# A change to a kernel

A Trainium2 kernel in Tile. Each change is traced through the code before it is run; then its result is given, and at the end why.

## The inputs

The reference program's inputs, by name, type and shape:

~~~text
L0_attn_x: float32 [8, 512, 128]
L0_attn_Wqkv: float32 [384, 128]
L0_attn_Wo: float32 [128, 128]
L0_ffn_Wqkv: float32 [6, 128, 3072]
L0_ffn_q_scale: float32 [6, 64]
L0_ffn_k_scale: float32 [6, 64]
L0_ffn_Wo: float32 [6, 1024, 128]
L0_ffn_ln_g: float32 [6, 128]
L0_ffn_ln_b: float32 [6, 128]
L0_ffn_W1: float32 [6, 128, 682]
L0_ffn_b1: float32 [6, 682]
L0_ffn_W2: float32 [6, 341, 128]
L0_ffn_b2: float32 [6, 128]
~~~

## The kernel

This version passes the check below.

~~~python
import math
from contextlib import ExitStack
import concourse.bass as bass
import concourse.tile as tile
from concourse import mybir
from concourse._compat import with_exitstack
from concourse.masks import make_identity
F32 = mybir.dt.float32
BF16 = mybir.dt.bfloat16
AF = mybir.ActivationFunctionType
ALU = mybir.AluOpType
AX = mybir.AxisListType
PSUM = bass.MemoryType.PSUM
P = 128
N = 512
NT = N // P
D = 128
H = 16
Q = 32
DH = D // H
NUM_ITER = 4
STJ_EPS = 1e-6
FAR = 1e18
DHL = 64
INNER = H * DHL
NPAIR = H // 2
WIN = 32
QB = 64
KB = QB + WIN
NQ = N // QB
HH = H // 2
HC = HH * DHL
NEG = -1e30
QK_SCALE = 8.0
LNSC = 2.0**20
DI = int(D * 4 * 2 / 3)
CH = [(c, min(P, DI - c)) for c in range(0, DI, P)]
NCH = len(CH)
@with_exitstack
def tile_kernel(
    ctx: ExitStack,
    tc: tile.TileContext,
    x: bass.AP,
    a_wqkv: bass.AP,
    a_wo: bass.AP,
    f_wqkv: bass.AP,
    f_qs: bass.AP,
    f_ks: bass.AP,
    f_wo: bass.AP,
    f_g: bass.AP,
    f_b: bass.AP,
    f_w1: bass.AP,
    f_b1: bass.AP,
    f_w2: bass.AP,
    f_b2: bass.AP,
    rot: bass.AP,
    out: bass.AP,
):
    nc = tc.nc
    NB = x.shape[0]
    DEPTH = f_wqkv.shape[0]
    const = ctx.enter_context(tc.tile_pool(name="const", bufs=1))
    ident = const.tile([P, P], F32, name="ident")
    make_identity(nc, ident)
    ident_h = const.tile([P, P], BF16, name="ident_h")
    nc.gpsimd.tensor_copy(ident_h, ident)
    eps_ln = const.tile([P, 1], F32, name="eps_ln")
    nc.gpsimd.memset(eps_ln, 1e-5)
    dram = ctx.enter_context(tc.tile_pool(name="dram", bufs=1, space=bass.MemoryType.DRAM))
    x2 = [dram.tile([N, D], F32, name=f"x2{b}") for b in range(NB)]
    xT = const.tile([P, NB, N], F32, name="xT")
    nc.scalar.preload_act_table_set("natural_log_exp_and_others")
    def normalized_T(pool, ppool, xb, dst):
        st = pool.tile([P, NT, 6], F32, name="st")
        mv = pool.tile([P, NT, 2], F32, name="mv")
        for c in range(NT):
            nc.vector.bn_stats(st[:, c, :], xb[:, c, :])
            nc.vector.bn_aggr(mv[:, c, :], st[:, c, :])
        rstd = pool.tile([P, NT], F32, name="rstd")
        nc.scalar.activation(rstd, mv[:, :, 1], AF.Ln, bias=eps_ln)
        nc.scalar.activation(rstd, rstd, AF.Exp, scale=-0.5)
        xn = pool.tile([P, NT, D], F32, name="xn", bufs=1)
        pt = ppool.tile([P, N], F32, name="pt", tag="misc")
        for c in range(NT):
            nc.vector.tensor_scalar(
                xn[:, c, :], xb[:, c, :], mv[:, c, 0:1], rstd[:, c : c + 1],
                ALU.subtract, ALU.mult,
            )
            nc.tensor.transpose(pt[:, c * P : (c + 1) * P], xn[:, c, :], ident)
        nc.scalar.copy(dst, pt)
    with ExitStack() as c1:
        k1 = c1.enter_context(tc.tile_pool(name="k1", bufs=1))
        bt = c1.enter_context(tc.tile_pool(name="bt", bufs=2))
        sp = c1.enter_context(tc.tile_pool(name="sp", bufs=1))
        dp = c1.enter_context(tc.tile_pool(name="dp", bufs=2))
        tr = c1.enter_context(tc.tile_pool(name="tr", bufs=2))
        sm = c1.enter_context(tc.tile_pool(name="sm", bufs=4))
        ps_s = c1.enter_context(tc.tile_pool(name="ps_s", bufs=4, space=PSUM))
        ps_t = c1.enter_context(tc.tile_pool(name="ps_t", bufs=2, space=PSUM))
        ps_m = c1.enter_context(tc.tile_pool(name="ps_m", bufs=1, space=PSUM))
        ps_o = c1.enter_context(tc.tile_pool(name="ps_o", bufs=1, space=PSUM))
        jmask = k1.tile([P, 4], F32, name="jmask")
        nc.gpsimd.memset(jmask, 1.0 / math.sqrt(DH))
        jm4 = k1.tile([P, 4, 4], F32, name="jm4")
        nc.gpsimd.memset(jm4, 0.0)
        for g in range(4):
            for j in range(4):
                nc.gpsimd.affine_select(
                    out=jm4[:, g, j : j + 1], in_=jmask[:, j : j + 1],
                    pattern=[[0, 1]], base=-(32 * g + 8 * j), channel_multiplier=1,
                    compare_op=ALU.is_ge, fill=0.0,
                )
                nc.gpsimd.affine_select(
                    out=jm4[:, g, j : j + 1], in_=jm4[:, g, j : j + 1],
                    pattern=[[0, 1]], base=32 * g + 8 * j + 7, channel_multiplier=-1,
                    compare_op=ALU.is_ge, fill=0.0,
                )
        nc.vector.tensor_reduce(
            jmask, jm4.rearrange("p g j -> p j g"), axis=AX.X, op=ALU.max
        )
        tri = k1.tile([P, Q], F32, name="tri")
        nc.gpsimd.memset(tri, 1.0)
        for g in range(3, -1, -1):
            for cols, fill in ((-1, 0.0), (0, 1.0))[: 2 if g else 1]:
                nc.gpsimd.affine_select(
                    out=tri, in_=tri, pattern=[[cols, Q]], base=-Q * g, channel_multiplier=1,
                    compare_op=ALU.is_ge, fill=fill,
                )
        far = k1.tile([P, N], F32, name="far")
        nc.gpsimd.memset(far, 0.0)
        nc.vector.tensor_scalar(far[:, N - Q : N], tri, 1.0, -FAR, ALU.subtract, ALU.mult)
        w_in = tr.tile([P, 4, D], F32, name="w_in", tag="dT")
        nc.sync.dma_start(w_in[:, 0:3, :], a_wqkv.rearrange("(c p) d -> p c d", p=P))
        nc.sync.dma_start(w_in[:, 3, :], a_wo)
        wT = k1.tile([P, 4, D], F32, name="wT")
        pw = ps_m.tile([P, N], F32, name="pw", tag="misc")
        for c in range(4):
            nc.tensor.transpose(pw[:, c * P : (c + 1) * P], w_in[:, c, :], ident)
        nc.scalar.copy(wT.rearrange("p c d -> p (c d)"), pw)
        xs = []
        def load_x():
            if len(xs) < NB:
                xb = bt.tile([P, NT, D], F32, name="xb", bufs=3)
                nc.sync.dma_start(xb, x[len(xs)].rearrange("(c p) d -> p c d", p=P))
                xs.append(xb)
        load_x()
        def project(b):
            load_x()
            xnT = bt.tile([P, N], F32, name="xnT", bufs=1)
            normalized_T(bt, ps_m, xs[b], xnT)
            qj = bt.tile([P, 4, N], F32, name="qj", bufs=1)
            pq = ps_m.tile([P, N], F32, name="pq", tag="misc")
            nc.tensor.matmul(pq, lhsT=wT[:, 0, :], rhs=xnT, start=True, stop=True)
            for j in range(4):
                nc.vector.tensor_scalar(
                    qj[:, j, :], pq, jmask[:, j : j + 1], None, ALU.mult
                )
            kn = bt.tile([P, N], F32, name="kn", bufs=1)
            pk = ps_m.tile([P, N], F32, name="pk", tag="misc")
            nc.tensor.matmul(pk, lhsT=wT[:, 1, :], rhs=xnT, start=True, stop=True)
            nc.scalar.activation(kn, pk, AF.Copy, scale=-1.0)
            va = bt.tile([P, NT, H, 32], F32, name="va")
            nc.gpsimd.memset(va[:, :, :, DH : DH + 1], 1.0)
            nc.gpsimd.memset(va[:, :, :, DH + 1 : 32], 0.0)
            pv = ps_m.tile([P, N], F32, name="pv", tag="misc")
            for c in range(NT):
                nc.tensor.matmul(
                    pv[:, c * P : (c + 1) * P], lhsT=xnT[:, c * P : (c + 1) * P],
                    rhs=wT[:, 2, :], start=True, stop=True,
                )
            nc.vector.tensor_copy(
                va[:, :, :, 0:DH], pv.rearrange("p (c h d) -> p c h d", c=NT, h=H)
            )
            return qj, kn, va
        def keys(W, a):
            return W - Q * (3 - a)
        def pieces(d, W):
            at = [sum(keys(W, c) for c in range(a)) for a in range(5)]
            return [d[:, at[a] : at[a + 1]] for a in range(4)]
        def block(b, rb, proj):
            W = (rb + 1) * P
            return dict(
                b=b, x=xs[b], rb=rb, W=W, proj=proj, ns=[None] * 4, nkb=rb + 1,
                dl=sm.tile([P, H], F32, name="dl"), o4=None,
            )
        def scores(t, j):
            rb, W, (qj, kn, va) = t["rb"], t["W"], t["proj"]
            ns = t["ns"][j] = sp.tile([P, 4 * W - 6 * Q], F32, name="ns", tag=f"ns{rb}{j}")
            nv = pieces(ns, W)
            mn = sm.tile([P, 4], F32, name="mn")
            s = [ps_s.tile([P, W], F32, name="s", tag="s") for a in range(4)]
            for a in range(4):
                q0 = rb * P + a * Q
                for g in range(4):
                    rows = slice(32 * g, 32 * g + 32)
                    nc.tensor.matmul(
                        s[a][rows, 0 : keys(W, a)], lhsT=qj[rows, j, q0 : q0 + Q],
                        rhs=kn[rows, 0 : keys(W, a)], start=True, stop=True,
                    )
            for a in range(4):
                nc.vector.tensor_tensor_reduce(
                    nv[a], s[a][:, 0 : keys(W, a)], far[:, N - keys(W, a) : N],
                    1.0, 3e38, ALU.add, ALU.min, mn[:, a : a + 1],
                )
            lam = sm.tile([P, 4], F32, name="lam")
            nc.vector.tensor_scalar(lam, mn, -1.0, 1.0, ALU.mult, ALU.add)
            for a in range(4):
                nc.vector.tensor_scalar(
                    nv[a], nv[a], lam[:, a : a + 1], STJ_EPS, ALU.add, ALU.max
                )
        def add_growth(t, d, j):
            W = t["W"]
            for a, (o, n) in enumerate(zip(pieces(d, W), pieces(t["ns"][j], W))):
                by = t["dl"][:, 4 * j + a : 4 * j + a + 1]
                nc.gpsimd.tensor_tensor(o, n, by.to_broadcast([P, keys(W, a)]), ALU.add)
        def newton(t, k):
            W, dl = t["W"], t["dl"]
            st = sm.tile([P, H, 2, 3], F32, name="stw")
            for j in range(4):
                ns = t["ns"][j]
                few = W <= 2 * P
                d = dp.tile([P, 4 * W - 6 * Q], F32, name="d", tag="df" if few else "d")
                dv, nv = pieces(d, W), pieces(ns, W)
                if k == 0:
                    nc.scalar.activation(d, ns, AF.Ln)
                elif few:
                    add_growth(t, d, j)
                    nc.scalar.activation(d, d, AF.Ln)
                else:
                    for a in range(4):
                        c = 4 * j + a
                        nc.scalar.activation(dv[a], nv[a], AF.Ln, bias=dl[:, c : c + 1])
                nc.scalar.activation(d, d, AF.Exp, scale=-1.0)
                for a in range(4):
                    nc.vector.bn_stats(st[:, 4 * j + a].rearrange("p u k -> p (u k)"), dv[a])
            mean = st[:, :, :, 1]
            s1 = sm.tile([P, H, 2], F32, name="s1")
            nc.vector.tensor_tensor(s1, mean, st[:, :, :, 0], ALU.mult)
            q2 = sm.tile([P, H, 2], F32, name="q2")
            nc.vector.tensor_tensor(q2, s1, mean, ALU.mult)
            nc.vector.tensor_tensor(q2, q2, st[:, :, :, 2], ALU.add)
            sw2 = sm.tile([P, H], F32, name="sw2")
            nc.vector.tensor_tensor(sw2, q2[:, :, 0], q2[:, :, 1], ALU.add)
            sw = sm.tile([P, H], F32, name="sw")
            nc.vector.scalar_tensor_tensor(
                sw, s1[:, :, 0], -1.0, s1[:, :, 1], ALU.add, ALU.add
            )
            nc.vector.reciprocal(sw2, sw2)
            nc.vector.tensor_tensor(sw, sw, sw2, ALU.mult)
            if k > 0:
                nc.vector.tensor_tensor(sw, sw, dl, ALU.add)
            nc.vector.tensor_scalar(dl, sw, 0.0, None, ALU.max)
        def attend_add(t, j):
            d = t["d"] = dp.tile([P, 4 * t["W"] - 6 * Q], F32, name="da", tag="da", bufs=3)
            if t["W"] <= 2 * P:
                add_growth(t, d, j)
        def attend_weigh(t, j):
            W, d = t["W"], t["d"]
            if W <= 2 * P:
                nc.scalar.activation(d, d, AF.Ln)
            else:
                for a, (o, n) in enumerate(zip(pieces(d, W), pieces(t["ns"][j], W))):
                    c = 4 * j + a
                    nc.scalar.activation(o, n, AF.Ln, bias=t["dl"][:, c : c + 1])
            nc.scalar.activation(d, d, AF.Exp, scale=-1.0)
            for v in pieces(d, W):
                diag = v[:, v.shape[1] - Q :]
                nc.gpsimd.tensor_tensor(diag, diag, tri, ALU.mult)
        def attend_sum(t, d, j):
            nkb, W, (qj, kn, va) = t["nkb"], t["W"], t["proj"]
            if j == 0:
                t["o4"] = bt.tile([P, 4, P], F32, name="o4")
            dT = tr.tile([P, nkb, 4, P], F32, name="dT", tag="dT")
            for a in range(4):
                d0 = sum(keys(W, c) for c in range(a))
                pt = ps_t.tile([P, nkb, P], F32, name="dTp", tag="t")
                for kb in range(nkb):
                    nc.tensor.transpose(
                        pt[:, kb, :], d[:, d0 + kb * P : d0 + (kb + 1) * P], ident
                    )
                nc.vector.tensor_copy(dT[:, :, a, :], pt)
            po = ps_o.tile([P, 4, Q], F32, name="po")
            for kb in range(nkb - 1):
                for g in range(4):
                    rows = slice(32 * g, 32 * g + 32)
                    nc.tensor.matmul(
                        po[rows, :, :], lhsT=va[:, kb, 4 * g + j, :],
                        rhs=dT[:, kb, :, rows], start=(kb == 0), stop=False,
                    )
            for a in range(4):
                seen = Q * (a + 1)
                for g in range(4):
                    rows = slice(32 * g, 32 * g + 32)
                    nc.tensor.matmul(
                        po[rows, a, :], lhsT=va[0:seen, nkb - 1, 4 * g + j, :],
                        rhs=dT[0:seen, nkb - 1, a, rows],
                        start=(nkb == 1), stop=(nkb == 1 or a == 3),
                    )
            nc.vector.tensor_copy(t["o4"][:, j, :], po.rearrange("p a q -> p (a q)"))
            if j == 3:
                attend_end(t)
                if t["rb"] == 1:
                    b, xb = t["b"], t["x"]
                    normalized_T(bt, ps_m, xb, xT[:, b, :])
                    nc.sync.dma_start(x2[b].rearrange("(c p) d -> p c d", p=P), xb)
        def attend_end(t):
            xb, rb, o4 = t["x"], t["rb"], t["o4"]
            pq = ps_m.tile([P, 4, 4, 32], F32, name="pq4", tag="misc")
            for j in range(4):
                nc.tensor.transpose(pq[:, j].rearrange("p g r -> p (g r)"), o4[:, j, :], ident)
            den = sm.tile([P, 4, 4], F32, name="den")
            nc.vector.reciprocal(den, pq[:, :, :, DH])
            o = bt.tile([P, H, DH], F32, name="o")
            nc.vector.tensor_tensor(
                o.rearrange("p (g j) d -> p j g d", j=4), pq[:, :, :, 0:DH],
                den.unsqueeze(3).to_broadcast([P, 4, 4, DH]), ALU.mult,
            )
            pT = ps_m.tile([P, P], F32, name="pT", tag="misc")
            nc.tensor.transpose(pT, o.rearrange("p h d -> p (h d)"), ident)
            oT = bt.tile([P, P], F32, name="oT")
            nc.scalar.copy(oT, pT)
            pr = ps_m.tile([P, P], F32, name="pr", tag="misc")
            nc.tensor.matmul(pr, lhsT=oT, rhs=wT[:, 3, :], start=True, stop=True)
            nc.vector.tensor_tensor(xb[:, rb, :], xb[:, rb, :], pr, ALU.add)
        work = [(b, rbs) for b in range(NB) for rbs in ((3, 0), (2, 1))]
        proj = project(0)
        nxt = [block(0, rb, proj) for rb in work[0][1]]
        for j in range(4):
            for t in nxt:
                scores(t, j)
        now, before, ready = [], [], None
        for w in range(len(work) + 1):
            before, now, nxt = now, nxt, []
            if w + 1 < len(work):
                b, rbs = work[w + 1]
                nxt = [block(b, rb, proj) for rb in rbs]
            for k in range(NUM_ITER):
                for u in range(2):
                    if before:
                        attend_add(before[u], k)
                    if nxt:
                        scores(nxt[u], k)
                    if now:
                        newton(now[u], k)
                    if ready:
                        attend_sum(*ready)
                        ready = None
                    if before:
                        attend_weigh(before[u], k)
                        ready = (before[u], before[u]["d"], k)
            if w + 2 < len(work) and work[w + 2][1][0] == 3:
                if ready:
                    attend_sum(*ready)
                    ready = None
                proj = project(work[w + 2][0])
        attend_sum(*ready)
    k2 = ctx.enter_context(tc.tile_pool(name="k2", bufs=1))
    wp = ctx.enter_context(tc.tile_pool(name="wp", bufs=1))
    wf = ctx.enter_context(tc.tile_pool(name="wf", bufs=2))
    vp = ctx.enter_context(tc.tile_pool(name="vp", bufs=2))
    qp = ctx.enter_context(tc.tile_pool(name="qp", bufs=2))
    tp = ctx.enter_context(tc.tile_pool(name="tp", bufs=2))
    ps_a = ctx.enter_context(tc.tile_pool(name="ps_a", bufs=4, space=PSUM))
    ps_b = ctx.enter_context(tc.tile_pool(name="ps_b", bufs=2, space=PSUM))
    ps_c = ctx.enter_context(tc.tile_pool(name="ps_c", bufs=1, space=PSUM))
    gate = k2.tile([P, NCH, N], F32, name="gate")
    nc.gpsimd.memset(gate[:, NCH - 1], 0.0)
    band = k2.tile([P, NT, KB], BF16, name="band")
    nc.gpsimd.memset(band, 0.0)
    for u in range(2):
        rows_u = band[u * QB : (u + 1) * QB]
        nc.gpsimd.affine_select(
            out=rows_u, in_=rows_u, pattern=[[0, NT], [1, KB]], base=0,
            channel_multiplier=-1, compare_op=ALU.is_ge, fill=NEG,
        )
        nc.gpsimd.affine_select(
            out=rows_u, in_=rows_u, pattern=[[0, NT], [-1, KB]], base=WIN,
            channel_multiplier=1, compare_op=ALU.is_ge, fill=NEG,
        )
    nc.gpsimd.memset(band[0:QB, 0, 0:WIN], NEG)
    rot_sb = k2.tile([P, 4, NT, DHL], F32, name="rot_sb")
    nc.sync.dma_start(rot_sb, rot.rearrange("t (c p) e -> p t c e", p=P))
    hd = DHL // 2
    qks = k2.tile([P, 4, DEPTH, DHL], F32, name="qks")
    for k, src in enumerate((f_qs, f_ks)):
        nc.sync.dma_start(qks[:, 2 * k], src.partition_broadcast(P))
        for u in range(2):
            nc.sync.dma_start(
                qks[:, 2 * k + 1, :, u * hd : (u + 1) * hd],
                src[:, (1 - u) * hd : (2 - u) * hd].partition_broadcast(P),
            )
    NV = 3 + 2 * NCH
    rows = tp.tile([DEPTH, NV, P], F32, name="rows", tag="prT")
    nc.vector.memset(rows, 0.0)
    for k, src in enumerate((f_g, f_b, f_b2)):
        nc.sync.dma_start(rows[:, k, :], src)
    for u in range(2):
        for k, (c0, cn) in enumerate(CH):
            nc.sync.dma_start(
                rows[:, 3 + u * NCH + k, 0:cn], f_b1[:, u * DI + c0 : u * DI + c0 + cn]
            )
    vec = k2.tile([P, NV, DEPTH], F32, name="vec")
    pvec = ps_a.tile([P, NV, DEPTH], F32, name="pvec", tag="mm")
    for k in range(NV):
        nc.tensor.transpose(pvec[:, k, :], rows[:, k, :], ident[:DEPTH, :DEPTH])
    nc.vector.tensor_copy(vec, pvec)
    def load_qkv(l, hv):
        w = wp.tile([P, 3, HC], F32, name="wqkv", tag=f"wqkv{hv}")
        for k in range(3):
            c0 = k * INNER + hv * HC
            nc.sync.dma_start(w[:, k, :], f_wqkv[l][:, c0 : c0 + HC])
        return w
    def load_wo(l, hv):
        wo = wp.tile([P, NPAIR // 2, D], F32, name="wo", tag=f"wo{hv}")
        nc.sync.dma_start(wo, f_wo[l][hv * HC : (hv + 1) * HC, :].rearrange("(c p) d -> p c d", p=P))
        return wo
    def tables(l):
        tab = wp.tile([P, 4, NT, DHL], F32, name="tab", bufs=2)
        root = math.sqrt(LNSC)
        for k in range(4):
            nc.vector.scalar_tensor_tensor(
                tab[:, k], rot_sb[:, k], root * QK_SCALE if k < 2 else root,
                qks[:, k, l, :].unsqueeze(1).to_broadcast([P, NT, DHL]), ALU.mult, ALU.mult,
            )
        return tab
    def load_ffn_weights(l):
        w1 = wf.tile([P, 2 * DI], F32, name="w1")
        nc.sync.dma_start(w1, f_w1[l])
        w2 = wf.tile([P, NCH, D], F32, name="w2")
        for k, (c0, cn) in enumerate(CH):
            nc.sync.dma_start(w2[:cn, k, :], f_w2[l][c0 : c0 + cn, :])
        return w1, w2
    def shifted(b, name):
        xs = tp.tile([P, N], F32, name=name)
        hf = D // 2
        nc.gpsimd.tensor_copy(xs[0:hf, :], xT[0:hf, b, :])
        nc.gpsimd.memset(xs[hf:D, 0:1], 0.0)
        nc.gpsimd.tensor_copy(xs[hf:D, 1:N], xT[hf:D, b, 0 : N - 1])
        return xs
    def begin(l, b, hv, xs):
        qn = [qp.tile([P, NT, HH, DHL], F32, name=f"qn{t}") for t in range(2)]
        v = vp.tile([P, NT, HC], F32, name="v", bufs=1)
        v3 = vp.tile([KB, NQ, HC], F32, name="v3")
        return dict(l=l, b=b, hv=hv, xs=xs, qn=qn, v=v, v3=v3)
    def prepare_qk(g, wqkv, tab, c):
        xs = g["xs"]
        lhsT = xs[:, c * P : (c + 1) * P]
        ss = tp.tile([P, 2, HH], F32, name="ss", bufs=3)
        for t in range(2):
            m = ps_a.tile([P, HH, DHL], F32, name="m", tag="mm")
            nc.tensor.matmul(
                m.rearrange("p h e -> p (h e)"), lhsT=lhsT, rhs=wqkv[:, t, :],
                start=True, stop=True,
            )
            sq = tp.tile([P, HH, DHL], F32, name="sq")
            nc.scalar.activation(sq, m, AF.Square)
            nc.vector.tensor_reduce(ss[:, t, :], sq, axis=AX.X, op=ALU.add)
            qc = g["qn"][t][:, c]
            nc.vector.tensor_tensor(
                qc, m, tab[:, 2 * t, c, :].unsqueeze(1).to_broadcast([P, HH, DHL]), ALU.mult
            )
            qr = tp.tile([P, HH, 2, hd], F32, name="qr")
            mh = m.rearrange("p h (u e) -> p h u e", u=2)
            for u in range(2):
                sw = tab[:, 2 * t + 1, c, u * hd : (u + 1) * hd]
                nc.vector.tensor_tensor(
                    qr[:, :, u, :], mh[:, :, 1 - u, :],
                    sw.unsqueeze(1).to_broadcast([P, HH, hd]), ALU.mult,
                )
            nc.gpsimd.tensor_tensor(qc, qc, qr.rearrange("p h u e -> p h (u e)"), ALU.add)
        gelus()
        nc.vector.tensor_scalar(ss, ss, 1e-24, None, ALU.max)
        nc.scalar.activation(ss, ss, AF.Ln, scale=LNSC)
        nc.scalar.activation(ss, ss, AF.Exp, scale=-0.5)
        for t in range(2):
            qc = g["qn"][t][:, c]
            nc.gpsimd.tensor_tensor(
                qc, qc, ss[:, t, :].unsqueeze(2).to_broadcast([P, HH, DHL]), ALU.mult
            )
    def prepare_v(g, wqkv, c):
        xs, v = g["xs"], g["v"]
        lhsT = xs[:, c * P : (c + 1) * P]
        pv = ps_a.tile([P, HC], F32, name="pv2", tag="mm")
        nc.tensor.matmul(
            pv, lhsT=lhsT, rhs=wqkv[:, 2, :],
            start=True, stop=True,
        )
        nc.scalar.copy(v[:, c, :], pv)
    def spread(g):
        v, v3 = g["v"], g["v3"]
        nc.gpsimd.memset(v3[0:WIN, 0, :], 0.0)
        for u in range(2):
            nc.sync.dma_start(v3[WIN:KB, u::2, :], v[u * QB : (u + 1) * QB])
        nc.sync.dma_start(v3[0:WIN, 1::2, :], v[QB - WIN : QB])
        nc.sync.dma_start(v3[0:WIN, 2::2, :], v[P - WIN : P, 0 : NT - 1])
    def turn(a):
        g, p = a["g"], a["p"]
        a["qT"] = qT = []
        for t in range(2):
            pt = ps_a.tile([P, N], F32, name="ptq", tag="mm")
            for c in range(NT):
                nc.tensor.transpose(
                    pt[:, c * P : (c + 1) * P],
                    g["qn"][t][:, c, 2 * p : 2 * p + 2, :].rearrange("p h e -> p (h e)"), ident,
                )
            q = tp.tile([P, N], F32, name=f"qT{t}")
            nc.scalar.copy(q, pt)
            qT.append(q)
    def weigh(a):
        qT = a["qT"]
        a["pr"] = pr = tp.tile([P, 2, NT, KB], F32, name="pr", bufs=3)
        nm = tp.tile([P, 2, NT], F32, name="nm")
        s = [ps_b.tile([P, NT, KB], F32, name="s2") for e in range(2)]
        for e in range(2):
            nc.tensor.matmul(
                s[e].rearrange("p c k -> p (c k)"), lhsT=ident_h,
                rhs=band.rearrange("p c k -> p (c k)"), start=True, stop=False,
            )
        for n in range(NQ):
            c, u = n // 2, n % 2
            k0 = max(n * QB - WIN, 0)
            for e in range(2):
                hr = slice(e * DHL, (e + 1) * DHL)
                nc.tensor.matmul(
                    s[e][u * QB : (u + 1) * QB, c, KB - (n + 1) * QB + k0 : KB],
                    lhsT=qT[0][hr, n * QB : (n + 1) * QB], rhs=qT[1][hr, k0 : (n + 1) * QB],
                    start=False, stop=(n >= NQ - 2),
                )
        for e in range(2):
            nc.vector.tensor_reduce(nm[:, e], s[e], axis=AX.X, op=ALU.max, negate=True)
            nc.vector.tensor_tensor(
                pr[:, e], s[e], nm[:, e].unsqueeze(2).to_broadcast([P, NT, KB]), ALU.add
            )
        flat = pr.rearrange("p e c k -> p (e c) k")
        nc.scalar.activation(flat, flat, AF.Exp)
    def share(a):
        flat = a["pr"].rearrange("p e c k -> p (e c) k")
        rs = tp.tile([P, 2 * NT], F32, name="rs")
        nc.vector.tensor_reduce(rs, flat, axis=AX.X, op=ALU.add)
        nc.vector.reciprocal(rs, rs)
        nc.gpsimd.tensor_tensor(
            flat, flat, rs.unsqueeze(2).to_broadcast([P, 2 * NT, KB]), ALU.mult
        )
    def turn_weights(a):
        pr = a["pr"]
        a["prT"] = prT = tp.tile([KB, 2, NT, P], F32, name="prT")
        for e in range(2):
            pT = ps_a.tile([KB, NT, P], F32, name="pT2", tag="mm")
            for c in range(NT):
                nc.tensor.transpose(pT[:, c, :], pr[:, e, c, :], ident)
            nc.scalar.copy(prT[:, e], pT)
    def gather(a):
        g, p, prT = a["g"], a["p"], a["prT"]
        po = ps_c.tile([P, N], F32, name="po2")
        for n in range(NQ):
            for e in range(2):
                h = 2 * p + e
                nc.tensor.matmul(
                    po[e * DHL : (e + 1) * DHL, n * QB : (n + 1) * QB],
                    lhsT=g["v3"][:, n, h * DHL : (h + 1) * DHL],
                    rhs=prT[:, e, n // 2, (n % 2) * QB : (n % 2 + 1) * QB],
                    start=True, stop=True,
                )
        a["oT"] = oT = tp.tile([P, N], F32, name="oT2")
        nc.scalar.copy(oT, po)
    def leave(a, wo, acc):
        g, p, oT = a["g"], a["p"], a["oT"]
        pp = g["hv"] * (NPAIR // 2) + p
        nc.tensor.matmul(
            acc, lhsT=wo[:, p, :], rhs=oT, start=(pp == 0), stop=(pp == NPAIR - 1)
        )
    waiting = []
    def gelus():
        if waiting:
            flat = waiting.pop().rearrange("p k n -> p (k n)")
            tc.no_sync_barrier()
            nc.scalar.activation(flat, flat, AF.Gelu)
            nc.scalar.preload_act_table_set("natural_log_exp_and_others")
            tc.no_sync_barrier()
    def feed_forward(b, l, w1, w2):
        xs = shifted(b, "xf")
        yield
        px = ps_a.tile([P, NT, D], F32, name="px", tag="mm")
        for c in range(NT):
            nc.tensor.transpose(px[:, c, :], xs[:, c * P : (c + 1) * P], ident)
        xt = tp.tile([P, NT, D], F32, name="xt", bufs=1)
        nc.scalar.copy(xt, px)
        st = tp.tile([P, NT, 6], F32, name="st")
        mv = tp.tile([P, NT, 2], F32, name="mv")
        for c in range(NT):
            nc.vector.bn_stats(st[:, c, :], xt[:, c, :])
            nc.vector.bn_aggr(mv[:, c, :], st[:, c, :])
        yield
        rn = tp.tile([P, NT], F32, name="rn")
        nc.scalar.activation(rn, mv[:, :, 1], AF.Ln, bias=eps_ln)
        nc.scalar.activation(rn, rn, AF.Exp, scale=-0.5)
        for c in range(NT):
            nc.vector.tensor_scalar(
                xt[:, c, :], xt[:, c, :], mv[:, c, 0:1], rn[:, c : c + 1],
                ALU.subtract, ALU.mult,
            )
        yield
        pn = ps_a.tile([P, N], F32, name="pn", tag="mm")
        for c in range(NT):
            nc.tensor.transpose(pn[:, c * P : (c + 1) * P], xt[:, c, :], ident)
        xn = tp.tile([P, N], F32, name="xn_ffn", bufs=1)
        nc.scalar.activation(
            xn, pn, AF.Identity, bias=vec[:, 1, l : l + 1], scale=vec[:, 0, l : l + 1]
        )
        yield
        for k, (c0, cn) in enumerate(CH):
            gp = ps_a.tile([P, N], F32, name="gp", tag="mm")
            nc.tensor.matmul(
                gp[:cn], lhsT=w1[:, DI + c0 : DI + c0 + cn], rhs=xn, start=True, stop=True
            )
            nc.vector.tensor_scalar(
                gate[:cn, k], gp[:cn], vec[:cn, 3 + NCH + k, l : l + 1], None, ALU.add
            )
        waiting.append(gate)
        yield
        for k, (c0, cn) in enumerate(CH):
            ap = ps_a.tile([P, N], F32, name="ap", tag="mm")
            nc.tensor.matmul(
                ap[:cn], lhsT=w1[:, c0 : c0 + cn], rhs=xn, start=True, stop=True
            )
            nc.vector.scalar_tensor_tensor(
                gate[:cn, k], ap[:cn], vec[:cn, 3 + k, l : l + 1], gate[:cn, k],
                ALU.add, ALU.mult,
            )
        tc.no_sync_barrier()
        yield
        y = ps_a.tile([P, N], F32, name="y2", tag="mm")
        for k, (c0, cn) in enumerate(CH):
            nc.tensor.matmul(
                y, lhsT=w2[:cn, k, :], rhs=gate[:cn, k], start=(k == 0), stop=(k == NCH - 1)
            )
        nc.vector.scalar_tensor_tensor(
            xT[:, b, :], y, vec[:, 2, l : l + 1], xT[:, b, :], ALU.add, ALU.add
        )
        if l == DEPTH - 1:
            xr = tp.tile([P, NT, D], F32, name="xr")
            nc.sync.dma_start(xr, x2[b].rearrange("(c p) d -> p c d", p=P))
            yield
            pf = ps_a.tile([P, NT, D], F32, name="pf", tag="mm")
            for c in range(NT):
                nc.tensor.transpose(pf[:, c, :], xT[:, b, c * P : (c + 1) * P], ident)
            nc.vector.tensor_tensor(xr, xr, pf, ALU.add)
            nc.sync.dma_start(out[b].rearrange("(c p) d -> p c d", p=P), xr)
    LAG = 2
    PH = NPAIR // 2
    halves = [(l, b, hv) for l in range(DEPTH) for b in range(NB) for hv in range(2)]
    wq = {hv: load_qkv(0, hv) for hv in range(2)}
    wo = {hv: load_wo(0, hv) for hv in range(2)}
    tab = {0: tables(0)}
    w12 = {0: load_ffn_weights(0)}
    groups = []
    def open_half(i):
        l, b, hv = halves[i]
        groups.append(begin(l, b, hv, shifted(b, "xs") if hv == 0 else groups[-1]["xs"]))
    def prepared(g):
        l, b, hv = g["l"], g["b"], g["hv"]
        spread(g)
        if l + 1 < DEPTH:
            if b == NB - 1:
                wq[hv] = load_qkv(l + 1, hv)
            if b == NB - 2 and hv == 0:
                tab[l + 1] = tables(l + 1)
                w12[l + 1] = load_ffn_weights(l + 1)
    open_half(0)
    for c in range(NT):
        prepare_qk(groups[0], wq[0], tab[0], c)
        prepare_v(groups[0], wq[0], c)
    prepared(groups[0])
    pairs, parts, acc = [], [], None
    t = -1
    while t < len(halves) * PH + LAG or parts:
        i, p = t // PH, t % PH
        a = done = ahead = None
        if 0 <= i < len(halves):
            a = dict(g=groups[i], p=p)
            pairs.append(a)
        if LAG <= t < len(pairs) + LAG:
            done = pairs[t - LAG]
        if a:
            turn(a)
        if 1 <= t < len(pairs) + 1:
            share(pairs[t - 1])
        if done:
            turn_weights(done)
        i, c = (t + 1) // PH + 1, (t + 1) % PH
        if i < len(halves):
            if c == 0:
                open_half(i)
            ahead = groups[i]
            prepare_qk(ahead, wq[ahead["hv"]], tab[ahead["l"]], c)
        gelus()
        if a:
            weigh(a)
        if done:
            gather(done)
        if ahead:
            prepare_v(ahead, wq[ahead["hv"]], c)
            if c == PH - 1:
                prepared(ahead)
        parts = [n for n in parts if next(n, n) is not n]
        if done:
            l, b, hv = (done["g"][n] for n in ("l", "b", "hv"))
            if done["p"] == 0 and hv == 0:
                acc = ps_c.tile([P, N], F32, name="acc")
            leave(done, wo[hv], acc)
            if done["p"] == PH - 1:
                if b == NB - 1 and l + 1 < DEPTH:
                    wo[hv] = load_wo(l + 1, hv)
                if hv == 1:
                    nc.vector.tensor_tensor(xT[:, b, :], xT[:, b, :], acc, ALU.add)
                    parts.append(feed_forward(b, l, *w12[l]))
        t += 1
def rotary():
    import numpy as np
    f = np.float32
    half = np.arange(0, DHL, 2, dtype=f)
    inv_freq = (f(1.0) / np.power(f(10000.0), half / f(DHL))).astype(f)
    t = np.arange(N, dtype=f)
    freqs = t[:, None] * inv_freq[None, :]
    base = ((half + f(0.4 * DHL)) / f(1.4 * DHL)).astype(f)
    scale = np.power(base[None, :], ((t - f(N // 2)) / f(WIN // 2))[:, None]).astype(f)
    cos, sin = np.cos(freqs).astype(f), np.sin(freqs).astype(f)
    tabs = []
    for sc in (scale, f(1.0) / scale):
        tabs += [np.tile(cos * sc, (1, 2)), np.concatenate([-sin * sc, sin * sc], 1)]
    return np.ascontiguousarray(np.stack(tabs).astype(f))
_INS = [
    "L0_attn_x", "L0_attn_Wqkv", "L0_attn_Wo", "L0_ffn_Wqkv", "L0_ffn_q_scale",
    "L0_ffn_k_scale", "L0_ffn_Wo", "L0_ffn_ln_g", "L0_ffn_ln_b", "L0_ffn_W1",
    "L0_ffn_b1", "L0_ffn_W2", "L0_ffn_b2",
]
def kernel(**inputs):
    import numpy as _np
    import concourse.bacc as _bacc
    import concourse.tile as _tile
    from concourse import mybir as _mybir
    from concourse.bass_utils import run_bass_kernel_spmd as _run
    nc = _bacc.Bacc("TRN2", target_bir_lowering=False, num_devices=1)
    arrays, args = {}, []
    for name in _INS + ["rotary"]:
        a = rotary() if name == "rotary" else _np.ascontiguousarray(inputs[name])
        arrays[f"in_{name}_dram"] = a
        args.append(
            nc.dram_tensor(
                f"in_{name}_dram", a.shape, _mybir.dt.from_np(a.dtype), kind="ExternalInput"
            ).ap()
        )
    shape = inputs["L0_attn_x"].shape
    args.append(nc.dram_tensor("out_0_dram", shape, F32, kind="ExternalOutput").ap())
    with _tile.TileContext(nc) as tc:
        tile_kernel(tc, *args)
    r = _run(nc, [arrays], core_ids=[0])
    return r.results[0]["out_0_dram"]
~~~

## The check

Each version is built for the chip and then run in the instruction-level simulator with its race detector on. The run must end, and the outputs must be finite and agree with the reference within bounds. A version can fail by a data race, a semaphore race, a deadlock, NaN or inf, wrong values, a read of memory that it has not written, or a refusal by the build. The simulator fills memory that was never written with NaN and refuses most reads of bytes that still belong to an earlier tile. Tile gives a tile its slot at its first write; tiles of one tag take their slots in the order in which the code first writes them, while other ready work may be reordered; a deadlock over slots is found when the kernel is built. The race detector takes semaphore waits and drains, with what follows from them, as order. Queue order serves between TensorE's matmuls and transposes, except in the row-tile case below; on another engine it does not order a compute instruction's write after an earlier compute instruction's read, whatever the distance. It also counts as data races, when nothing orders them, two engines on one PSUM bank and 32-partition quadrant, reads included; two matmuls from different row tiles of one tiling mode into one bank and quadrant; and two Pool instructions in which different Q7 cores both read or both write the same 16 partitions, the cores being counted from each operand's start partition. A wait on an engine's compute instruction covers its earlier compute instructions. Most reads of SBUF or PSUM bytes last written under another tensor's name are refused, padding included.

## Change 1, to the kernel above

~~~diff
--- before.py
+++ after.py
@@ -25,9 +25,10 @@
 INNER = H * DHL
 NPAIR = H // 2
 WIN = 32
-QB = 64
+QB = 32
 KB = QB + WIN
 NQ = N // QB
+UB = P // QB
 HH = H // 2
 HC = HH * DHL
 NEG = -1e30
@@ -361,13 +362,13 @@
     qp = ctx.enter_context(tc.tile_pool(name="qp", bufs=2))
     tp = ctx.enter_context(tc.tile_pool(name="tp", bufs=2))
     ps_a = ctx.enter_context(tc.tile_pool(name="ps_a", bufs=4, space=PSUM))
-    ps_b = ctx.enter_context(tc.tile_pool(name="ps_b", bufs=2, space=PSUM))
+    ps_b = ctx.enter_context(tc.tile_pool(name="ps_b", bufs=1, space=PSUM))
     ps_c = ctx.enter_context(tc.tile_pool(name="ps_c", bufs=1, space=PSUM))
     gate = k2.tile([P, NCH, N], F32, name="gate")
     nc.gpsimd.memset(gate[:, NCH - 1], 0.0)
     band = k2.tile([P, NT, KB], BF16, name="band")
     nc.gpsimd.memset(band, 0.0)
-    for u in range(2):
+    for u in range(UB):
         rows_u = band[u * QB : (u + 1) * QB]
         nc.gpsimd.affine_select(
             out=rows_u, in_=rows_u, pattern=[[0, NT], [1, KB]], base=0,
@@ -406,9 +407,16 @@
     nc.vector.tensor_copy(vec, pvec)
     def load_qkv(l, hv):
         w = wp.tile([P, 3, HC], F32, name="wqkv", tag=f"wqkv{hv}")
-        for k in range(3):
+        for k in range(2):
             c0 = k * INNER + hv * HC
             nc.sync.dma_start(w[:, k, :], f_wqkv[l][:, c0 : c0 + HC])
+        c0 = 2 * INNER + hv * HC
+        cols = f_wqkv[l][:, c0 : c0 + HC].rearrange("i (p e d) -> i e p d", e=2, d=DHL)
+        for e in range(2):
+            nc.sync.dma_start(
+                w[:, 2, e * (HC // 2) : (e + 1) * (HC // 2)].rearrange("i (p d) -> i p d", d=DHL),
+                cols[:, e],
+            )
         return w
     def load_wo(l, hv):
         wo = wp.tile([P, NPAIR // 2, D], F32, name="wo", tag=f"wo{hv}")
@@ -440,7 +448,7 @@
     def begin(l, b, hv, xs):
         qn = [qp.tile([P, NT, HH, DHL], F32, name=f"qn{t}") for t in range(2)]
         v = vp.tile([P, NT, HC], F32, name="v", bufs=1)
-        v3 = vp.tile([KB, NQ, HC], F32, name="v3")
+        v3 = vp.tile([P, NQ, HC // 2], F32, name="v3")
         return dict(l=l, b=b, hv=hv, xs=xs, qn=qn, v=v, v3=v3)
     def prepare_qk(g, wqkv, tab, c):
         xs = g["xs"]
@@ -488,11 +496,16 @@
         nc.scalar.copy(v[:, c, :], pv)
     def spread(g):
         v, v3 = g["v"], g["v3"]
-        nc.gpsimd.memset(v3[0:WIN, 0, :], 0.0)
-        for u in range(2):
-            nc.sync.dma_start(v3[WIN:KB, u::2, :], v[u * QB : (u + 1) * QB])
-        nc.sync.dma_start(v3[0:WIN, 1::2, :], v[QB - WIN : QB])
-        nc.sync.dma_start(v3[0:WIN, 2::2, :], v[P - WIN : P, 0 : NT - 1])
+        for e in range(2):
+            at = slice(e * KB, e * KB + WIN)
+            nc.gpsimd.memset(v3[at, 0, :], 0.0)
+            for u in range(UB):
+                own = v[u * QB : (u + 1) * QB, :, e * (HC // 2) : (e + 1) * (HC // 2)]
+                nc.sync.dma_start(v3[e * KB + WIN : (e + 1) * KB, u::UB, :], own)
+                if u < UB - 1:
+                    nc.sync.dma_start(v3[at, u + 1 :: UB, :], own)
+                else:
+                    nc.sync.dma_start(v3[at, UB::UB, :], own[:, 0 : NT - 1])
     def turn(a):
         g, p = a["g"], a["p"]
         a["qT"] = qT = []
@@ -508,33 +521,34 @@
             qT.append(q)
     def weigh(a):
         qT = a["qT"]
-        a["pr"] = pr = tp.tile([P, 2, NT, KB], F32, name="pr", bufs=3)
+        a["pr"] = pr = tp.tile([P, NT, 2, KB], F32, name="pr", bufs=3)
         nm = tp.tile([P, 2, NT], F32, name="nm")
-        s = [ps_b.tile([P, NT, KB], F32, name="s2") for e in range(2)]
+        both = ps_b.tile([P, 2, N], F32, name="s2")
+        s = both[:, :, 0 : NT * KB].rearrange("p e (c k) -> p e c k", c=NT)
         for e in range(2):
             nc.tensor.matmul(
-                s[e].rearrange("p c k -> p (c k)"), lhsT=ident_h,
+                both[:, e, 0 : NT * KB], lhsT=ident_h,
                 rhs=band.rearrange("p c k -> p (c k)"), start=True, stop=False,
             )
         for n in range(NQ):
-            c, u = n // 2, n % 2
+            c, u = n // UB, n % UB
             k0 = max(n * QB - WIN, 0)
             for e in range(2):
                 hr = slice(e * DHL, (e + 1) * DHL)
                 nc.tensor.matmul(
-                    s[e][u * QB : (u + 1) * QB, c, KB - (n + 1) * QB + k0 : KB],
+                    s[u * QB : (u + 1) * QB, e, c, KB - (n + 1) * QB + k0 : KB],
                     lhsT=qT[0][hr, n * QB : (n + 1) * QB], rhs=qT[1][hr, k0 : (n + 1) * QB],
-                    start=False, stop=(n >= NQ - 2),
-                )
-        for e in range(2):
-            nc.vector.tensor_reduce(nm[:, e], s[e], axis=AX.X, op=ALU.max, negate=True)
-            nc.vector.tensor_tensor(
-                pr[:, e], s[e], nm[:, e].unsqueeze(2).to_broadcast([P, NT, KB]), ALU.add
-            )
-        flat = pr.rearrange("p e c k -> p (e c) k")
+                    start=False, stop=(n >= NQ - UB),
+                )
+        nc.vector.tensor_reduce(nm, s, axis=AX.X, op=ALU.max, negate=True)
+        nc.vector.tensor_tensor(
+            pr.rearrange("p c e k -> p e c k"), s,
+            nm.unsqueeze(3).to_broadcast([P, 2, NT, KB]), ALU.add,
+        )
+        flat = pr.rearrange("p c e k -> p (c e) k")
         nc.scalar.activation(flat, flat, AF.Exp)
     def share(a):
-        flat = a["pr"].rearrange("p e c k -> p (e c) k")
+        flat = a["pr"].rearrange("p c e k -> p (c e) k")
         rs = tp.tile([P, 2 * NT], F32, name="rs")
         nc.vector.tensor_reduce(rs, flat, axis=AX.X, op=ALU.add)
         nc.vector.reciprocal(rs, rs)
@@ -543,22 +557,22 @@
         )
     def turn_weights(a):
         pr = a["pr"]
-        a["prT"] = prT = tp.tile([KB, 2, NT, P], F32, name="prT")
-        for e in range(2):
-            pT = ps_a.tile([KB, NT, P], F32, name="pT2", tag="mm")
-            for c in range(NT):
-                nc.tensor.transpose(pT[:, c, :], pr[:, e, c, :], ident)
-            nc.scalar.copy(prT[:, e], pT)
+        a["prT"] = prT = tp.tile([P, NT, P], F32, name="prT")
+        pT = ps_a.tile([P, NT, P], F32, name="pT2", tag="mm")
+        for c in range(NT):
+            nc.tensor.transpose(pT[:, c, :], pr[:, c].rearrange("p e k -> p (e k)"), ident)
+        nc.scalar.copy(prT, pT)
     def gather(a):
         g, p, prT = a["g"], a["p"], a["prT"]
         po = ps_c.tile([P, N], F32, name="po2")
         for n in range(NQ):
+            c, u = n // UB, n % UB
             for e in range(2):
-                h = 2 * p + e
+                rows = slice(e * KB, (e + 1) * KB)
                 nc.tensor.matmul(
                     po[e * DHL : (e + 1) * DHL, n * QB : (n + 1) * QB],
-                    lhsT=g["v3"][:, n, h * DHL : (h + 1) * DHL],
-                    rhs=prT[:, e, n // 2, (n % 2) * QB : (n % 2 + 1) * QB],
+                    lhsT=g["v3"][rows, n, p * DHL : (p + 1) * DHL],
+                    rhs=prT[rows, c, u * QB : (u + 1) * QB],
                     start=True, stop=True,
                 )
         a["oT"] = oT = tp.tile([P, N], F32, name="oT2")
~~~

### Trace

1. The diff, hunk by hunk.
- Constants: QB 64→32, KB 96→64, NQ 8→16, new UB = 4.
- `ps_b`: bufs 2→1.
- `band`: now [128, 4, 64] bf16, built in four 32-partition strips.
- `load_qkv`: the V columns of `w[:, 2, :]` are loaded in (e, p, d) order by two DMAs.
- `begin`: `v3` becomes [128, 16, 256], with head parity e on partitions e·64..e·64+63.
- `spread`: new memsets and DMAs into `v3`.
- `weigh`: one PSUM tile `both` [128, 2, 512]; `pr` becomes (c, e, k); one reduce and one add over both heads.
- `share`: `flat` is regrouped as (c e).
- `turn_weights`: one `pT` [128, 4, 128]; `prT` becomes [128, 4, 128].
- `gather`: the operands are sliced by `rows = slice(e * KB, (e + 1) * KB)`.

2. Space. `both` is 2·512·4 = 4096 bytes, two banks. The PSUM total is ps_a 4 + ps_b 2 + ps_c 2 (`po2`, `acc`) = 8 banks. `pT` is 4·128·4 = 2048 bytes, one bank. In SBUF, `v3` stays at 16·256·4 = 16 KiB. `pr` shrinks from 3072 to 2048 bytes. Tag `prT` is still sized by `rows` (9·128·4 = 4608 bytes). Nothing grows.

3. The band mask. In strip u with local row r, the first select keeps k − r ≥ 0 and the second keeps 32 + r − k ≥ 0. So k runs from r to r+32, at most 63 < KB. Column k stands for key n·32 − 32 + k, which gives keys q−32..q. `memset(band[0:QB, 0, 0:WIN], NEG)` masks block n = 0 only.
Do the selects at new start partitions 32 and 96 bring a Pool core conflict? Counted from the operand's start, each strip uses cores 0 and 1. The full `memset(band, 0.0)` writes partitions 32..63 with cores 2 and 3. The select on that strip reads and rewrites those bytes, so it is a read after write on tile `band`, and Tile puts a wait on it. Different strips share no partitions.

4. The V weights. `cols` splits the 512 columns as (p=4, e=2, d=64), so local head = 2p+e. `w[:, 2, e*256 + p*64 + d]` receives head 2p+e. The two DMAs fill all 512 columns, in 256-byte runs. `prepare_v` therefore writes `v[:, c, e*256 + p*64 + d]`.

5. `spread`. Block n = 4c+u holds tokens c·128 + 32u.., which are `v[u*32:(u+1)*32, c]`.
- Own rows: `v3[e*64+32 : e*64+64, u::4]` has 4 blocks and matches `own` [32, 4, 256].
- Preceding rows for u = 0, 1, 2: `u+1::4` gives n = 1,5,9,13, then 2,..,14, then 3,..,15, 4 blocks each.
- For u = 3: `4::4` gives n = 4, 8, 12 from c = 0..2, 3 blocks.
- Block n = 0 comes from the memset, at partitions 0..31 and 64..95.

Every byte of `v3` is written exactly once. The two memsets use cores 0 and 1 on disjoint partitions.

6. The score matmuls in `weigh`. Here e selects the row tile: `hr` starts at 0 or 64, with K = 64. Do the two row tiles meet in one bank? `both[:, 0]` is bytes 0..2047 and `both[:, 1]` is bytes 2048..4095 of a bank-padded tile. So e = 0 writes the first bank and e = 1 the second, and no conflict arises.
- n = 0: k0 = 0, columns 64 − 32 + 0 = 32..63, u = 0.
- n = 5: k0 = 128, columns 64 − 192 + 128 = 0..63, c = 1, u = 1.
- n = 15: k0 = 448, columns 0..63, keys 448..511.

The `ident_h` matmul with `start=True` writes columns 0..255 on all 128 partitions of its bank and sets those bits, so the scores add onto the mask. `stop` is set for n = 12..15, the last matmul in each quadrant. Columns 256..511 of each bank are never written, and `s = both[:, :, 0 : NT * KB]` never reads them.

7. The reduce and add. `s` has three free dims with steps 512, 64, 1, all inside the 1024-element row of `both`. `nm` is (e, c), which matches the view `p e c k` of `pr`. Each instruction has one PSUM input. With bufs = 1, the next `weigh` waits for these two VectorE readers, which depend only on work traced earlier, so no slot cycle forms. In `share`, `rs` is reduced from and applied to the same (c e) view.

8. `turn_weights`. `pr[:, c]` is 2·64 = 128 contiguous columns. Its transpose puts (e, k) on partition e·64+k and the query on the free axis. All 128 partitions of `pT` are written for c = 0..3 before `nc.scalar.copy(prT, pT)`. The layout matches `v3`: `rows` picks head e's 64 keys in both operands, so the indices in `gather` are right.

9. `gather`, row tiles. Before the change, both operands started at partition 0 for either e, so there was one row tile. Now e = 0 reads partitions 0..63 and e = 1 reads 64..127: two row tiles with K = 64 and M = 64, in one tiling mode. `po` [128, 512] fp32 is a single bank. Do the two row tiles hit the same bank and quadrant?
- n = 0, e = 0: row tile 0, output partitions 0..63, quadrants 0 and 1.
- n = 0, e = 1: row tile 64, output partitions 64..127, quadrants 2 and 3.
- n = 7 and n = 15 follow the same split, since the output slice `e * DHL` depends on e alone.

Each quadrant of `po` is therefore written by one row tile only. The Trainium skill, "PSUM — Partial Sum Buffer", records the measured collision for different row tiles on one bank × quadrant, and different quadrants of one bank running clean for engine pairs. It also quotes a vendor warning about row tiles on the same bank with no mention of quadrants. The check's stated rule is bank and quadrant, and the line `po[e * DHL : (e + 1) * DHL, ...]` meets that rule.

10. Tile positions and neighbours. The Trainium skill, "TensorE: Matmul & The Clock Gate", asks that the row position match the operand start and the column position match the output start, at 0/32/64/96. Gather uses (0, 0) and (64, 64), and weigh uses (0 or 64, 32u), all of them legal. Every gather matmul has `start=True, stop=True`. Its start clears bits but not data, so earlier column blocks survive to `nc.scalar.copy(oT, po)`. Across trips, `po2` is reused only after that copy, and the same e-to-quadrant split holds. The neighbours `leave` and `prepare_v` write other banks. The removed per-e loops held no manual waits, since Tile derives them from the tiles.

11. Weighing. No certain fault was found: shapes, coverage of `v3`, PSUM space and mask indices all close on printed lines. The riskiest new access is the pair of row tiles writing the single bank `po` in `gather`. It is closed by `po[e * DHL : (e + 1) * DHL, ...]`, which keeps them in separate quadrants. A stricter per-bank treatment would show up as a data race. Next in risk is `both`, closed by its 512-element stride per e. The version is expected to pass.

Verdict before the run: it passes the check (chance of passing: 80 in 100).

### Result

The version passed the check. It also gave the right result on a Trainium2 chip.

## Why change 1 passed

A near version failed with a data race:

~~~text
PsumBankConflict: PSUM bank conflict (core 0): PE WRITE(s2_19295) and the earlier PE WRITE(s2_19295) both use PSUM bank 4, partitions 0-31, and nothing orders them: the earlier instruction is PE instruction #6491 and engine PE is only synchronized with PE instructions through #6488. PSUM collision: two Tensor Engine matmuls from different row tiles (stationary operands at SBUF partitions 0 and 64, tiling mode 64x32) write the same PSUM bank quadrant (partitions 0-31 and 0-31) without ordering. The PE array runs different row tiles of one tiling mode concurrently; on trn2 this is NRT error 1004 (PSUM_COLLISION) at 4 or more fp32 columns per matmul and silently wrong sums at 1-2 columns.
[cut]
~~~

From that version to this one (the hunks that bear on the fault; 6 others are left out):

~~~diff
--- before.py
+++ after.py
@@ -363,21 +363,21 @@
     tp = ctx.enter_context(tc.tile_pool(name="tp", bufs=2))
     ps_a = ctx.enter_context(tc.tile_pool(name="ps_a", bufs=4, space=PSUM))
-    ps_b = ctx.enter_context(tc.tile_pool(name="ps_b", bufs=2, space=PSUM))
+    ps_b = ctx.enter_context(tc.tile_pool(name="ps_b", bufs=1, space=PSUM))
     ps_c = ctx.enter_context(tc.tile_pool(name="ps_c", bufs=1, space=PSUM))
     gate = k2.tile([P, NCH, N], F32, name="gate")
     nc.gpsimd.memset(gate[:, NCH - 1], 0.0)
-    band = k2.tile([P, 2, NT, KB], BF16, name="band")
+    band = k2.tile([P, NT, KB], BF16, name="band")
     nc.gpsimd.memset(band, 0.0)
     for u in range(UB):
         rows_u = band[u * QB : (u + 1) * QB]
         nc.gpsimd.affine_select(
-            out=rows_u, in_=rows_u, pattern=[[0, 2], [0, NT], [1, KB]], base=0,
+            out=rows_u, in_=rows_u, pattern=[[0, NT], [1, KB]], base=0,
             channel_multiplier=-1, compare_op=ALU.is_ge, fill=NEG,
         )
         nc.gpsimd.affine_select(
-            out=rows_u, in_=rows_u, pattern=[[0, 2], [0, NT], [-1, KB]], base=WIN,
+            out=rows_u, in_=rows_u, pattern=[[0, NT], [-1, KB]], base=WIN,
             channel_multiplier=1, compare_op=ALU.is_ge, fill=NEG,
         )
-    nc.gpsimd.memset(band[0:QB, :, 0, 0:WIN], NEG)
+    nc.gpsimd.memset(band[0:QB, 0, 0:WIN], NEG)
     rot_sb = k2.tile([P, 4, NT, DHL], F32, name="rot_sb")
     nc.sync.dma_start(rot_sb, rot.rearrange("t (c p) e -> p t c e", p=P))
@@ -515,11 +522,13 @@
     def weigh(a):
         qT = a["qT"]
-        a["pr"] = pr = tp.tile([P, 2, NT, KB], F32, name="pr", bufs=3)
+        a["pr"] = pr = tp.tile([P, NT, 2, KB], F32, name="pr", bufs=3)
         nm = tp.tile([P, 2, NT], F32, name="nm")
-        s = ps_b.tile([P, 2, NT, KB], F32, name="s2")
-        nc.tensor.matmul(
-            s.rearrange("p e c k -> p (e c k)"), lhsT=ident_h,
-            rhs=band.rearrange("p e c k -> p (e c k)"), start=True, stop=False,
-        )
+        both = ps_b.tile([P, 2, N], F32, name="s2")
+        s = both[:, :, 0 : NT * KB].rearrange("p e (c k) -> p e c k", c=NT)
+        for e in range(2):
+            nc.tensor.matmul(
+                both[:, e, 0 : NT * KB], lhsT=ident_h,
+                rhs=band.rearrange("p c k -> p (c k)"), start=True, stop=False,
+            )
         for n in range(NQ):
             c, u = n // UB, n % UB
~~~

The place most exposed is the score matmuls in `weigh`. Their operands are sliced by `hr`, which starts at partition 0 for e = 0 and 64 for e = 1: two row tiles. Both write the same output partitions `u * QB : (u + 1) * QB`, so only the bank can separate them. The deciding rule comes from the check and the message: two row tiles of one tiling mode may not write one bank and quadrant unordered. The Trainium skill, "PSUM — Partial Sum Buffer", reports that collision as measured on trn2.

The near version had `s = ps_b.tile([P, 2, NT, KB], F32, name="s2")`: 2·4·64·4 = 2048 bytes, one bank for both heads. Its message names `s2`, bank 4, partitions 0-31, stationary operands at 0 and 64; likely the e = 0 and e = 1 matmuls of a block with u = 0. This version has `both = ps_b.tile([P, 2, N], F32, name="s2")`, where e steps 512 fp32, a whole bank, and `bufs=1` holds PSUM at 4 + 2 + 2 = 8 banks. The original kernel was protected by a separate `s2` tile per e.

In `gather` the two row tiles share the bank of `po` but write quadrants 0-1 and 2-3. The skill quotes a vendor warning stated per bank; the check and the message go by quadrant, and the chip result was right.

The trace in hindsight. No step's conclusion is false. Step 6 decided it: it asked whether the two row tiles meet in one bank and closed that with the byte ranges 0..2047 and 2048..4095 of `both`, the line whose absence the near version's message shows. Step 11 ranked `gather` above `both`; the recorded conflict arose on `s2`. The doubt left in steps 9 and 11, a per-bank treatment of `po`, is settled: the check passed, and the chip run gave the right result with row tiles 0 and 64 on separate quadrants of one bank. Step 6 rested on Tile starting the two-bank tile at a bank boundary, which no printed line shows and the pass supports.

To carry over. When a change shrinks or merges PSUM tiles written by matmuls whose operands start at different partitions, compute in bytes which bank and 32-partition quadrant each row tile writes. Unordered matmuls from two row tiles of one tiling mode with the same output partitions need outputs in different 2 KiB banks.
